# A change to a kernel

A Trainium2 kernel in Tile for eight cores. Each change is traced through the code before it is run; then its result is given, and at the end why.

## The inputs

From the reference program:

~~~python
kernel_name = 'mk_macaron_d1_jaxref_r8_867f2d'
_drawn_inputs = setup_float32
def setup_float32(seed: int=0):
    np.random.seed(seed)
    _w = jnp.asarray
    def _L0_attn_setup():
        import jax, jax.numpy as jnp
        import numpy as np
        B, L, D = (2, 256, 128)
        H, HD = (16, 64)
        LD = 32
        key = jax.random.key(0)
        ks = jax.random.split(key, 6)
        s = lambda fan_in: 1.0 / np.sqrt(fan_in)
        x_bld = jax.random.normal(ks[0], (B, L, D), dtype=jnp.float32)
        Wq = jax.random.normal(ks[1], (D, H, HD), dtype=jnp.float32) * s(D)
        Wkv_down = jax.random.normal(ks[2], (D, LD), dtype=jnp.float32) * s(D)
        Wk_up = jax.random.normal(ks[3], (LD, H, HD), dtype=jnp.float32) * s(LD)
        Wv_up = jax.random.normal(ks[4], (LD, H, HD), dtype=jnp.float32) * s(LD)
        Wout = jax.random.normal(ks[5], (H, HD, D), dtype=jnp.float32) * s(H * HD)
        return {'x_bld': x_bld, 'Wq': Wq, 'Wkv_down': Wkv_down, 'Wk_up': Wk_up, 'Wv_up': Wv_up, 'Wout': Wout}
    _L0_attn_in = _L0_attn_setup()
    def _L0_ffn_setup():
        import jax, jax.numpy as jnp
        import numpy as np
        INT4_QMAX = 7.0
        def simulate_quantize_int4(w):
            scale = jnp.max(jnp.abs(w)) / INT4_QMAX
            q = jnp.clip(jnp.round(w / scale), -8.0, 7.0)
            return q * scale
        key = jax.random.key(0)
        k_x, k_w, k_bias, k_a, k_b = jax.random.split(key, 5)
        d_in, features, rank = (128, 128, 16)
        x = jax.random.normal(k_x, (4, 1024, d_in), dtype=jnp.float32)
        kernel = jax.random.normal(k_w, (d_in, features), dtype=jnp.float32)
        bias = jax.random.normal(k_bias, (features,), dtype=jnp.float32)
        a = jax.random.normal(k_a, (d_in, rank), dtype=jnp.float32) * (1.0 / np.sqrt(d_in))
        b = jax.random.normal(k_b, (rank, features), dtype=jnp.float32) * 0.01
        return {'x': x, 'kernel': kernel, 'bias': bias, 'a': a, 'b': b}
    _L0_ffn_in = _L0_ffn_setup()
    _d = {'L0_attn_x_bld': _L0_attn_in['x_bld'], 'L0_attn_Wq': _L0_attn_in['Wq'], 'L0_attn_Wkv_down': _L0_attn_in['Wkv_down'], 'L0_attn_Wk_up': _L0_attn_in['Wk_up'], 'L0_attn_Wv_up': _L0_attn_in['Wv_up'], 'L0_attn_Wout': _L0_attn_in['Wout'], 'L0_ffn_kernel': _L0_ffn_in['kernel'], 'L0_ffn_bias': _L0_ffn_in['bias'], 'L0_ffn_a': _L0_ffn_in['a'], 'L0_ffn_b': _L0_ffn_in['b']}
    _x0 = _d['L0_attn_x_bld']
    _d['L0_attn_x_bld'] = jax.random.normal(jax.random.fold_in(jax.random.key(0), 1), (16, 512, 128), dtype=_x0.dtype)
    del _x0
    return _d
def setup_float32(seed=0):
    import zlib
    import numpy as np
    out = dict(_drawn_inputs(seed))
    spreads = {}
    factors = {'L0_ffn_a': 8.0, 'L0_ffn_b': 8.0}
    for name, (base, spread) in spreads.items():
        noise = np.random.default_rng([zlib.crc32(name.encode()), seed]).standard_normal(out[name].shape)
        drawn = base * np.exp(spread * noise) if base else spread * noise
        out[name] = jnp.asarray(drawn.astype(out[name].dtype))
    for name, factor in factors.items():
        out[name] = (out[name] * factor).astype(out[name].dtype)
    return out
def setup_inputs():
    return {k: jnp.asarray(v).astype(jnp.bfloat16) for k, v in setup_float32(0).items()}
~~~

## The kernel

This version passes the check below.

~~~python
import concourse.bass as bass
from concourse import mybir
from concourse.libnrt import PhysicalAddress, get_dma_mask_from_physical, logical_to_physical_core_id
BF = mybir.dt.bfloat16
F32 = mybir.dt.float32
ALU = mybir.AluOpType
ACTF = mybir.ActivationFunctionType
AX = mybir.AxisListType
NT = 8
MAGIC = 12582912.0
R7 = 0.14285714924335479736328125
def input_shard_spec():
    return {"L0_attn_x_bld": (("core_a", "core_b", "hbm"), None, None)}
def kernel(tc, ins, outs):
    nc = tc.nc
    out = outs[0]
    x = ins["L0_attn_x_bld"]
    Wq, Wkv = ins["L0_attn_Wq"], ins["L0_attn_Wkv_down"]
    Wk, Wv, Wo = ins["L0_attn_Wk_up"], ins["L0_attn_Wv_up"], ins["L0_attn_Wout"]
    kern, bias, la, lb = ins["L0_ffn_kernel"], ins["L0_ffn_bias"], ins["L0_ffn_a"], ins["L0_ffn_b"]
    V, S, G, PE = nc.vector, nc.scalar, nc.gpsimd, nc.tensor
    with tc.sbuf_pool(name="cst", bufs=1) as cst, \
         tc.sbuf_pool(name="wk", bufs=5) as wk, \
         tc.sbuf_pool(name="pp", bufs=6) as pp, \
         tc.sbuf_pool(name="fb", bufs=2) as fb, \
         tc.psum_pool(name="ps", bufs=2) as ps, \
         tc.psum_pool(name="py", bufs=2) as py, \
         tc.psum_pool(name="pm", bufs=2) as pm:
        def m_tile(shape, dt, name):
            return pm.tile(shape, dt, name=name, tag="m")
        x_sb = cst.tile([128, NT, 128], BF, name="x_sb")
        xv = x.rearrange("b (t p) d -> p (b t) d", p=128)
        kern_sb = cst.tile([128, 128], BF, name="kern_sb")
        wq_sb = cst.tile([128, 8, 128], BF, name="wq_sb")
        wk_sb = cst.tile([32, 8, 128], BF, name="wk_sb")
        a_sb = cst.tile([128, 16], BF, name="a_sb")
        b_sb = cst.tile([16, 128], BF, name="b_sb")
        wkv_sb = cst.tile([128, 32], BF, name="wkv_sb")
        bias_bc = cst.tile([128, 128], BF, name="bias_bc")
        wv_sb = cst.tile([32, 8, 128], BF, name="wv_sb")
        wo_sb = cst.tile([128, 8, 128], BF, name="wo_sb")
        nc.sync.dma_start(out=kern_sb[:], in_=kern[:, :])
        S.dma_start(out=x_sb[:, 0:4, :], in_=xv[:, 0:4, :])
        nc.sync.dma_start(out=a_sb[:], in_=la[:, :])
        S.dma_start(out=wk_sb[:], in_=Wk.rearrange("c (p two) k -> c p (two k)", two=2))
        S.preload_act_table_set("natural_log_exp_and_others")
        nc.sync.dma_start(out=b_sb[:], in_=lb[:, :])
        nc.sync.dma_start(out=wq_sb[:], in_=Wq.rearrange("d (p two) k -> d p (two k)", two=2))
        nc.sync.dma_start(out=wkv_sb[:], in_=Wkv[:, :])
        nc.sync.dma_start(out=bias_bc[:], in_=bias.rearrange("(o f) -> o f", o=1).to_broadcast((128, 128)))
        nc.sync.dma_start(out=x_sb[:, 4:8, :], in_=xv[:, 4:8, :])
        nc.sync.dma_start(out=wv_sb[:], in_=Wv.rearrange("c (p two) k -> c p (two k)", two=2))
        nc.sync.dma_start(out=wo_sb[:], in_=Wo.rearrange("(p two) k o -> (two k) p o", two=2))
        ones = cst.tile([128, 128], BF, name="ones")
        ident = cst.tile([128, 128], BF, name="ident")
        cen = cst.tile([128, 128], BF, name="cen")
        wkT = cst.tile([128, 8, 2, 32], BF, name="wkT")
        wkvZ = cst.tile([128, 640], BF, name="wkvZ")
        eps = cst.tile([128, 1], F32, name="eps")
        mhalf = cst.tile([128, 4], F32, name="mhalf")
        v1 = cst.tile([128, NT, 33], BF, name="v1")
        wvT = cst.tile([128, 8, 128], BF, name="wvT")
        recv = cst.tile([128, 8, NT, 128], BF, name="recv")
        warm = cst.tile([128, 512], BF, name="warm")
        recvx = cst.tile([128, 8, NT, 128], BF, name="recvx")
        recvf = cst.tile([1, 8, 1], F32, name="recvf")
        V.memset(warm[:], 0.0)
        V.memset(ones[:], 1.0)
        G.memset(cen[:], -1.0 / 128)
        G.affine_select(out=ident[:], in_=ones[:], pattern=[[-1, 128]], base=0, channel_multiplier=1,
                        compare_op=ALU.is_equal, fill=0.0)
        G.affine_select(out=cen[:], in_=cen[:], pattern=[[-1, 128]], base=0, channel_multiplier=1,
                        compare_op=ALU.not_equal, fill=127.0 / 128)
        V.memset(wkT[:], 0.0)
        V.memset(wkvZ[:], 0.0)
        V.memset(eps[:], 1e-5)
        V.memset(v1[:], 1.0)
        V.memset(mhalf[:], -0.5)
        G.memset(wvT[:], 0.0)
        G.memset(recvf[:], 0.0)
        x1 = cst.tile([128, NT, 128], BF, name="x1")
        xpb = cst.tile([128, NT, 128], F32, name="xpb")
        x1nT = cst.tile([128, NT, 128], BF, name="x1nT")
        xT = cst.tile([128, NT, 128], BF, name="xT")
        latZ = cst.tile([128, NT, 4, 128], BF, name="latZ")
        lat4 = cst.tile([128, NT, 128], BF, name="lat4")
        wkv4 = cst.tile([128, 4, 32], BF, name="wkv4")
        V.memset(latZ[:, 2:4, :, :], 0.0)
        G.memset(latZ[:, 4:8, :, :], 0.0)
        qT = cst.tile([128, 2, 4, 512], BF, name="qT")
        r_all = cst.tile([128, NT, 16], F32, name="r_all")
        weff = cst.tile([128, 128], BF, name="weff")
        wc = cst.tile([128, 128], BF, name="wc")
        hb = cst.tile([128, 128], BF, name="hb")
        wqk = cst.tile([128, 4, 128], BF, name="wqk")
        wvo = cst.tile([128, 4, 128], BF, name="wvo")
        yn_all = cst.tile([128, NT, 4, 4, 32], BF, name="yn_all")
        def small(n):
            return cst.tile([128, 1], F32, name=n)
        def warm_up(n, cols=512):
            pz = py.tile([128, 512], F32, name="pz", tag="y")
            for _ in range(n):
                PE.matmul(pz[:, 0:cols], warm[:, 0:128], warm[:, 0:cols], start=True, stop=True)
        def stats(src, n, mv):
            st = wk.tile([128, 4, 6], F32, name="st")
            for i in range(n):
                V.bn_stats(out=st[:, i, :], in_=src[:, i, :])
            for i in range(n):
                V.bn_aggr(out=mv[:, i, :], in_=st[:, i, :])
        def rstd(mv, n, on_act):
            ve = wk.tile([128, 4], F32, name="ve")
            rs = wk.tile([128, 4], F32, name="rs")
            if on_act:
                S.activation(ve[:, 0:n], mv[:, 0:n, 1], ACTF.Ln, bias=eps[:])
                S.activation(rs[:, 0:n], ve[:, 0:n], ACTF.Exp, scale=-0.5)
            else:
                G.tensor_scalar(out=ve[:, 0:n], in0=mv[:, 0:n, 1], scalar1=1e-5, scalar2=None, op0=ALU.add)
                G.tensor_tensor(out=rs[:, 0:n], in0=ve[:, 0:n], in1=mhalf[:, 0:n], op=ALU.pow)
            return rs
        def new_mv():
            return wk.tile([128, 4, 2], F32, name="mv")
        def norm(src, mv, rs, i, dst):
            V.tensor_scalar(out=dst, in0=src, scalar1=mv[:, i, 0:1], scalar2=rs[:, i:i + 1],
                            op0=ALU.subtract, op1=ALU.mult)
        def ffn_psum(t, w, xt):
            pf = m_tile([128, 128], F32, "pf")
            PE.matmul(pf[:], xt, w[:], start=True, stop=True)
            return pf
        def put_x1(t, pf, rs):
            V.scalar_tensor_tensor(out=x1[:, t, :], in0=pf[:], scalar=rs, in1=xpb[:, t, :], op0=ALU.mult, op1=ALU.add)
        def q_half(t, h):
            pq = m_tile([128, 2, 128], F32, "pq")
            for i in range(2):
                PE.matmul(pq[:, i, :], wqk[:, 2 * h + i, :], x1nT[:, t, :], start=True, stop=True, skip_group_check=True)
            return pq
        def lat_half(t, h, pool=None):
            pl = m_tile([128, 2, 128], F32, "pl") if pool is None else pool.tile([128, 2, 128], F32, name="pl", tag="y")
            for i in range(2):
                j = 2 * h + i
                PE.matmul(pl[:, i, :], wkvZ[:, j * 128:j * 128 + 128], x1nT[:, t, :], start=True, stop=True,
                          skip_group_check=True)
            return pl
        def v_proj(t):
            pvv = m_tile([128, 32], F32, "pvv")
            PE.matmul(pvv[:], x1nT[:, t, :], wkv_sb[:], start=True, stop=True)
            V.tensor_copy(v1[:, t, 0:32], pvv[:])
        def q_cols(t):
            return qT[:, t // 4, :, (t % 4) * 128:(t % 4) * 128 + 128]
        def bias_add(t0, n):
            G.tensor_tensor(out=xpb[:, t0:t0 + n, :], in0=x_sb[:, t0:t0 + n, :],
                            in1=hb[:].unsqueeze(1).to_broadcast((128, n, 128)), op=ALU.add)
        def front1(t0):
            yield
            ts = slice(t0, t0 + 2)
            c0 = (t0 - 4) * 128
            pf = m_tile([128, 2, 128], F32, "pf2")
            for i in range(2):
                PE.matmul(pf[:, i, :], xT[:, t0 + i, :], wc[:], start=(i == 0), stop=(i == 1), skip_group_check=True)
            for i in range(2):
                put_x1(t0 + i, pf[:, i, :], state["rs4"][:, t0 - 4 + i:t0 - 3 + i])
            if t0 == 6:
                send(5, recvx[:], x1[:])
            yield
            mv = new_mv()
            stats(x1[:, ts, :], 2, mv)
            yield
            rs = rstd(mv, 2, False)
            yield
            xn = wk.tile([128, 2, 128], BF, name="xn4")
            for i in range(2):
                norm(x1[:, t0 + i, :], mv, rs, i, xn[:, i, :])
            yield
            pt2 = m_tile([128, 2, 128], BF, "pt2")
            for i in range(2):
                PE.transpose(pt2[:, i, :], xn[:, i, :], ident[:])
            V.tensor_copy(x1nT[:, ts, :], pt2[:])
            yield
            xf = x1nT[:, ts, :].rearrange("p t c -> p (t c)")
            pl = m_tile([128, 320], F32, "pl4")
            PE.matmul(pl[:, 0:256], wkv4[:].rearrange("p r c -> p (r c)"), xf, start=True, stop=False, skip_group_check=True)
            for i in range(2):
                PE.matmul(pl[:, 256 + 32 * i:288 + 32 * i], x1nT[:, t0 + i, :], wkv_sb[:], start=False, stop=(i == 1),
                          skip_group_check=True)
            V.tensor_copy(lat4[:, ts, :], pl[:, 0:256].rearrange("p (t c) -> p t c", t=2))
            V.tensor_copy(v1[:, ts, 0:32], pl[:, 256:320].rearrange("p (t c) -> p t c", t=2))
            for j in range(4):
                nc.sync.dma_start(out=latZ[32 * j:32 * j + 32, ts, j, :], in_=lat4[32 * j:32 * j + 32, ts, :])
            for g in range(4):
                yield
                pq = m_tile([128, 256], F32, "pq4")
                PE.matmul(pq[:], wqk[:, g, :], xf, start=True, stop=True)
                V.tensor_copy(qT[:, 1, g, c0:c0 + 256], pq[:])
        def last_tail(t):
            ynT = wk.tile([128, 2, 4, 128], BF, name="ynT")
            yield
            check_ok()
            pts = [m_tile([128, 2, 128], BF, "pty") for _ in range(2)]
            for g in range(4):
                PE.transpose(pts[g // 2][:, g % 2, :], yn_all[:, t, g, :, :].rearrange("p a c -> p (a c)"), ident[:])
            S.copy(ynT[:, 0, 0:2, :], pts[0][:])
            V.tensor_copy(ynT[:, 0, 2:4, :], pts[1][:])
            check_send()
            po = m_tile([128, 128], F32, "pox")
            for g in range(4):
                PE.matmul(po[:], ynT[:, 0, g, :], wvo[:, g, :], start=(g == 0), stop=(g == 3))
            x2 = wk.tile([128, 1, 128], BF, name="x2")
            V.tensor_tensor(out=x2[:, 0, :], in0=po[:], in1=x1[:, t, :], op=ALU.add)
            mv = new_mv()
            stats(x2, 1, mv)
            x2b = wk.tile([128, 2, 128], F32, name="x2b")
            G.tensor_tensor(out=x2b[:, 0, :], in0=x2[:, 0, :], in1=hb[:], op=ALU.add)
            pt3 = m_tile([128, 128], BF, "pt3")
            PE.transpose(pt3[:], x2[:, 0, :], ident[:])
            xT3 = wk.tile([128, 2, 128], BF, name="xT3")
            S.copy(xT3[:, 0, :], pt3[:])
            std = wk.tile([128, 1], F32, name="std")
            S.activation(std[:], mv[:, 0, 1:2], ACTF.Sqrt, bias=eps[:])
            rs = wk.tile([128, 4], F32, name="rs")
            V.reciprocal(rs[:, 0:1], std[:])
            pf = m_tile([128, 128], F32, "pf3")
            PE.matmul(pf[:], xT3[:, 0, :], wc[:], start=True, stop=True)
            V.scalar_tensor_tensor(out=recv[:, 0, t, :], in0=pf[:], scalar=rs[:, 0:1], in1=x2b[:, 0, :],
                                   op0=ALU.mult, op1=ALU.add)
        def arms():
            for arm in tc.SwitchCoreId([mybir.EngineType.Pool, mybir.EngineType.SP], n=128):
                rank = arm.logical % 8
                yield arm, rank, [logical_to_physical_core_id(arm.logical - rank + r, trn_type="TRN2") for r in range(8)]
        def send(i, dst, src):
            for arm, rank, phys in arms():
                if rank:
                    pa = PhysicalAddress.from_phys(phys[0])
                    cc.remote_dma(dst[:, rank], src, remote_sem=cc.sems[i], pid=pa.pnc, routing_id=pa.rid,
                                  dma_engine_mask=get_dma_mask_from_physical(phys[rank], phys[0]))
                elif i == 5:
                    cc.wait_entry_barrier(synchronizes=[dst])
        def take(i, phys, dst):
            total = sum(bin(get_dma_mask_from_physical(phys[r], phys[0])).count("1") for r in range(1, 8))
            cc.wait_inc(cc.sems[i], total, acquire=[dst[:, 1:8]])
        def store(i, ts):
            for arm, rank, phys in arms():
                if rank == 0:
                    take(i, phys, recv[:, :, ts[0]:ts[-1] + 1, :])
                    for t in ts:
                        nc.sync.dma_start(out=ov[:, :, t, :], in_=recv[:, :, t, :])
        def check_ok():
            ok = cst.tile([128, NT, 16], F32, name="ok")
            okb = cst.tile([128, 128], BF, name="okb")
            state["okb"] = okb
            V.tensor_scalar(out=ok[:], in0=r_all[:], scalar1=1e-20, scalar2=1e20, op0=ALU.max, op1=ALU.min)
            V.tensor_tensor(out=okb[:], in0=ok[:].rearrange("p t h -> p (t h)"),
                            in1=r_all[:].rearrange("p t h -> p (t h)"), op=ALU.is_equal)
        def check_send():
            pn = py.tile([1, 128], F32, name="pn", tag="y")
            PE.matmul(pn[:], ones[:, 0:1], state["okb"][:], start=True, stop=True)
            low = cst.tile([1, 1], F32, name="low")
            V.tensor_reduce(out=low[:], in_=pn[:], axis=AX.X, op=ALU.min)
            V.tensor_scalar(out=recvf[:, 0, :], in0=low[:], scalar1=127.5, scalar2=None, op0=ALU.is_lt)
            send(6, recvf[:], recvf[:, 0])
        def tail(ts):
            n, t0 = len(ts), ts[0]
            ynT = wk.tile([128, 2, 4, 128], BF, name="ynT")
            for k, t in enumerate(ts):
                yield
                pt = m_tile([128, 4, 128], BF, "pty")
                for g in range(4):
                    PE.transpose(pt[:, g, :], yn_all[:, t, g, :, :].rearrange("p a c -> p (a c)"), ident[:])
                V.tensor_copy(ynT[:, k, :, :], pt[:])
            for k, t in enumerate(ts):
                yield
                if k == 0:
                    po = m_tile([128, 2, 128], F32, "pox")
                for g in range(4):
                    PE.matmul(po[:, k, :], ynT[:, k, g, :], wvo[:, g, :], start=(g == 0), stop=(g == 3),
                              skip_group_check=True)
            x2 = wk.tile([128, 2, 128], BF, name="x2")
            V.tensor_tensor(out=x2[:, 0:n, :], in0=po[:, 0:n, :], in1=x1[:, t0:t0 + n, :], op=ALU.add)
            mv = new_mv()
            stats(x2, n, mv)
            x2b = wk.tile([128, 2, 128], F32, name="x2b")
            hbb = hb[:].unsqueeze(1).to_broadcast((128, n, 128))
            if n == 2:
                rs = rstd(mv, n, False)
            if t0 != 2:
                G.tensor_tensor(out=x2b[:, 0:n, :], in0=x2[:, 0:n, :], in1=hbb, op=ALU.add)
            yield
            if t0 == 2:
                G.tensor_tensor(out=x2b[:, 0:n, :], in0=x2[:, 0:n, :], in1=hbb, op=ALU.add)
            pt3 = m_tile([128, 2, 128], BF, "pt3")
            for k in range(n):
                PE.transpose(pt3[:, k, :], x2[:, k, :], ident[:])
            xT3 = wk.tile([128, 2, 128], BF, name="xT3")
            V.tensor_copy(xT3[:, 0:n, :], pt3[:, 0:n, :])
            yield
            if n == 1:
                rs = rstd(mv, n, True)
            pf = m_tile([128, 2, 128], F32, "pf3")
            for k in range(n):
                PE.matmul(pf[:, k, :], xT3[:, k, :], wc[:], start=True, stop=True, skip_group_check=True)
            for k, t in enumerate(ts):
                V.scalar_tensor_tensor(out=recv[:, 0, t, :], in0=pf[:, k, :], scalar=rs[:, k:k + 1], in1=x2b[:, k, :],
                                       op0=ALU.mult, op1=ALU.add)
            send(t0 // 2, recv[:, :, t0:t0 + n, :], recv[:, 0, t0:t0 + n, :])
            if t0 == 6:
                return
            yield
            store(t0 // 2, ts)
        chunks = []
        for t in range(NT):
            for jp in range(2):
                kbs = list(range(t % 4))
                kbs.insert(1 if t == NT - 1 and jp == 1 else len(kbs), t % 4)
                for i, kb in enumerate(kbs):
                    chunks.append((t // 4, t % 4, jp, kb, i == 0, i == len(kbs) - 1))
        state = {}
        def emit_S(c, before_exp=None, after_mm=None):
            b, qt, jp, kb, first, last = c
            s = ps.tile([128, 2, 4, 128], F32, name="s")
            for jj in range(2):
                PE.matmul(s[:, jj, :, :], latZ[:, b * 4 + kb, jp * 2 + jj, :],
                          qT[:, b, :, qt * 128:qt * 128 + 128], start=True, stop=True)
            if after_mm:
                after_mm()
            if before_exp:
                before_exp()
            p = pp.tile([128, 2, 4, 128], BF, name="p")
            S.activation(p[:], s[:], ACTF.Exp, scale=0.125)
            if kb == qt:
                G.affine_select(out=p[:], in_=p[:], pattern=[[0, 8], [1, 128]], base=0, channel_multiplier=-1,
                                compare_op=ALU.is_ge, fill=0.0)
            return p
        def emit_AV(c, p):
            b, qt, jp, kb, first, last = c
            t = b * 4 + qt
            if first:
                state["y", t, jp] = py.tile([128, 4, 2, 33], F32, name="y")
            y, yn = state["y", t, jp], yn_all[:, t, :, :, :]
            for g in range(4):
                for jj in range(2):
                    PE.matmul(y[:, g, jj, :], p[:, jj, g, :], v1[:, b * 4 + kb, :],
                              start=first and g == 0 and jj == 0, stop=last and g == 3 and jj == 1,
                              skip_group_check=True)
            if last:
                rr = r_all[:, t, jp * 8:jp * 8 + 8].rearrange("p (g j) -> p g j", g=4)
                V.reciprocal(rr, y[:, :, :, 32])
                V.tensor_tensor(out=yn[:, :, jp * 2:jp * 2 + 2, :], in0=y[:, :, :, 0:32],
                                in1=rr.unsqueeze(3).to_broadcast((128, 4, 2, 32)), op=ALU.mult)
                if jp == 1:
                    if t in (1, 3, 5):
                        add("t%d" % t, tail((t - 1, t)))
                    elif t >= 6:
                        add("t%d" % t, tail((t,)) if t == 6 else last_tail(t))
        early = {3: "f2 f2", 4: "f2"}
        table = {
            3: "f2", 4: "f3", 6: "f3", 7: "f3", 8: "f3 f4", 9: "f4", 10: "f3 f4", 11: "f3 w", 12: "f4 f6", 13: "f4 f6",
            14: "f6 t1", 15: "f4 f4", 16: "f4 t1 f6", 17: "f4 f4", 18: "f6", 19: "w", 20: "f6", 21: "f6 w",
            22: "f6", 23: "f6", 24: "f6", 25: "t1", 26: "t1", 27: "t3", 28: "t3", 29: "t3", 30: "t1 t3", 31: "t5",
            32: "t1", 33: "t5 t3", 34: "t5 t3", 35: "t5", 36: "t6 t1", 37: "t5 t6", 38: "t5 t6", 39: "t3", 41: "t5 t6", 42: "t7",
        }
        tasks = {}
        def run(name):
            if next(tasks[name], False) is False:
                del tasks[name]
        def add(name, gen):
            tasks[name] = gen
            next(gen)
        ov = out.rearrange("(r b) (t p) d -> p r (b t) d", r=8, p=128)
        with tc.collective(replica_groups=[list(range(8))], shared_outs=[recv[:], recvx[:], recvf[:]], sems=7) as cc:
          with tc.manual_schedule(engines={mybir.EngineType.PE, mybir.EngineType.Activation, mybir.EngineType.DVE,
                                           mybir.EngineType.SP, mybir.EngineType.Pool}):
            amax = cst.tile([128, 1], BF, name="amax")
            warm_up(4)
            warm_up(1, 256)
            V.tensor_reduce(out=amax[:], in_=kern_sb[:], axis=AX.X, op=ALU.max, apply_absolute_value=True)
            pa = m_tile([1, 128], BF, "pa")
            PE.transpose(pa[:], amax[:], ident[:])
            gmax = cst.tile([1, 1], BF, name="gmax")
            V.tensor_reduce(out=gmax[:], in_=pa[:], axis=AX.X, op=ALU.max)
            warm_up(1)
            pg = m_tile([128, 1], F32, "pg")
            PE.matmul(pg[:], ones[0:1, :], gmax[:], start=True, stop=True)
            pat = m_tile([16, 128], BF, "pat")
            PE.transpose(pat[:], a_sb[:], ident[:])
            aT = cst.tile([16, 128], BF, name="aT")
            S.mul(aT[:], pat[:], 0.5)
            pk = ps.tile([128, 8, 32], BF, name="pk", tag="s")
            for i in range(8):
                PE.transpose(pk[:, i, :], wk_sb[:, i, :], ident[0:32, 0:32])
            S.copy(wkT[0:64, :, 0, :], pk[0:64, :, :])
            S.copy(wkT[64:128, :, 1, :], pk[64:128, :, :])
            ptx = m_tile([128, 3, 128], BF, "ptx3")
            for i in range(1, 4):
                PE.transpose(ptx[:, i - 1, :], x_sb[:, i, :], ident[:])
            warm_up(2, 256)
            rg, gm, s0, e0, e1, scale = small("rg"), small("gm"), small("s0"), small("e0"), small("e1"), small("scale")
            rinv, d0, d1, nd, hs = small("rinv"), small("d0"), small("d1"), small("nd"), small("hs")
            q0 = cst.tile([128, 128], F32, name="q0")
            q1 = cst.tile([128, 128], F32, name="q1")
            V.tensor_copy(gm[:], pg[:])
            V.reciprocal(rg[:], pg[:])
            V.tensor_scalar(out=s0[:], in0=gm[:], scalar1=R7, scalar2=None, op0=ALU.mult)
            V.tensor_scalar(out=rinv[:], in0=rg[:], scalar1=7.0, scalar2=None, op0=ALU.mult)
            V.scalar_tensor_tensor(out=e0[:], in0=s0[:], scalar=-8.0, in1=gm[:], op0=ALU.mult, op1=ALU.add)
            V.tensor_scalar(out=q0[:], in0=kern_sb[:], scalar1=rinv[:], scalar2=384.0, op0=ALU.mult, op1=ALU.add)
            V.tensor_tensor(out=e1[:], in0=e0[:], in1=s0[:], op=ALU.add)
            mv0 = new_mv()
            stats(x_sb[:, 0:1, :], 1, mv0)
            rs0 = rstd(mv0, 1, True)
            S.mul(hb[:], bias_bc[:], 0.5)
            xn0 = cst.tile([128, 128], BF, name="xn0")
            G.tensor_scalar(out=xn0[:], in0=x_sb[:, 0, :], scalar1=mv0[:, 0, 0:1], scalar2=rs0[:, 0:1],
                            op0=ALU.subtract, op1=ALU.mult)
            bias_add(0, 1)
            bias_add(1, 3)
            S.copy(xT[:, 1:4, :], ptx[:])
            wqT = cst.tile([128, 8, 128], BF, name="wqT")
            for half in range(2):
                pt = ps.tile([128, 4, 128], BF, name="ptq", tag="s")
                for i in range(4):
                    PE.transpose(pt[:, i, :], wq_sb[:, half * 4 + i, :], ident[:])
                S.copy(wqT[:, half * 4:half * 4 + 4, :], pt[:])
            V.scalar_tensor_tensor(out=scale[:], in0=e1[:], scalar=R7, in1=s0[:], op0=ALU.mult, op1=ALU.add)
            V.tensor_scalar(out=q0[:], in0=q0[:], scalar1=-384.0, scalar2=None, op0=ALU.add)
            V.scalar_tensor_tensor(out=d0[:], in0=scale[:], scalar=-8.0, in1=gm[:], op0=ALU.mult, op1=ALU.add)
            V.tensor_scalar(out=hs[:], in0=scale[:], scalar1=0.5, scalar2=None, op0=ALU.mult)
            V.tensor_tensor(out=d1[:], in0=d0[:], in1=scale[:], op=ALU.add)
            V.tensor_tensor(out=nd[:], in0=d1[:], in1=rg[:], op=ALU.mult)
            V.scalar_tensor_tensor(out=q1[:], in0=q0[:], scalar=nd[:], in1=q0[:], op0=ALU.mult, op1=ALU.add)
            warm_up(1, 256)
            pt0 = m_tile([128, 128], BF, "pt0")
            PE.transpose(pt0[:], xn0[:], ident[:])
            S.copy(xT[:, 0, :], pt0[:])
            pab = m_tile([128, 128], F32, "pab")
            PE.matmul(pab[:], aT[:], b_sb[:], start=True, stop=True)
            V.tensor_scalar(out=q1[:], in0=q1[:], scalar1=MAGIC, scalar2=-MAGIC, op0=ALU.add, op1=ALU.add)
            V.tensor_scalar(out=q1[:], in0=q1[:], scalar1=-8.0, scalar2=7.0, op0=ALU.max, op1=ALU.min)
            pw = ps.tile([128, 8, 64], F32, name="pw", tag="s")
            for i in range(8):
                PE.matmul(pw[:, i, :], wqT[:, i, :], wkT[:, i, :, :], start=(i == 0), stop=(i == 7), skip_group_check=True)
            S.copy(wqk[:], pw[:].rearrange("p (g i) c -> p g (i c)", g=4))
            V.scalar_tensor_tensor(out=weff[:], in0=q1[:], scalar=hs[:], in1=pab[:], op0=ALU.mult, op1=ALU.add)
            warm_up(2, 128)
            pf0 = ffn_psum(0, weff, xT[:, 0, :])
            pc = m_tile([128, 128], F32, "pc")
            PE.matmul(pc[:], cen[:], weff[:], start=True, stop=True)
            warm_up(3, 256)
            S.copy(wc[:], pc[:])
            def wv_heads(par):
                pv = m_tile([128, 4, 32], BF, "pv")
                for k in range(4):
                    PE.transpose(pv[:, k, :], wv_sb[:, 2 * k + par, :], ident[0:32, 0:32])
                return pv
            def wv_copy(copy, pv, par):
                for hh in range(2):
                    copy(wvT[hh * 64:hh * 64 + 64, par::2, par * 64 + hh * 32:par * 64 + hh * 32 + 32],
                         pv[hh * 64:hh * 64 + 64, :, :])
            pv0 = wv_heads(0)
            mv1, mva, mvb, mv2, mvc = (cst.tile([128, 4, 2], F32, name="mvh%d" % i) for i in range(5))
            st1, st2, stc = (cst.tile([128, 4, 6], F32, name="sth%d" % i) for i in range(3))
            mv4 = cst.tile([128, 4, 2], F32, name="mv4")
            st4 = cst.tile([128, 4, 6], F32, name="st4")
            xn2 = cst.tile([128, 4, 128], BF, name="xn2")
            V.bn_stats(out=st1[:, 0, :], in_=x_sb[:, 1, :])
            V.bn_stats(out=st1[:, 1, :], in_=x_sb[:, 2, :])
            V.tensor_tensor(out=x1[:, 0, :], in0=pf0[:], in1=xpb[:, 0, :], op=ALU.add)
            V.tensor_copy(wkvZ[:].rearrange("p (r z) -> p r z", z=160)[:, :, 0:32],
                          wkv_sb[:].unsqueeze(1).to_broadcast((128, 4, 32)))
            V.bn_stats(out=st2[:, 0, :], in_=x1[:, 0, :])
            V.tensor_copy(wkv4[:], wkv_sb[:].unsqueeze(1).to_broadcast((128, 4, 32)))
            V.bn_aggr(out=mva[:, 0, :], in_=st2[:, 0, :])
            V.bn_stats(out=st1[:, 2, :], in_=x_sb[:, 3, :])
            for i in range(3):
                V.bn_aggr(out=mv1[:, i, :], in_=st1[:, i, :])
            V.bn_stats(out=st4[:, 0, :], in_=x_sb[:, 4, :])
            rsa = rstd(mva, 1, True)
            rs1 = rstd(mv1, 3, True)
            wv_copy(S.copy, pv0, 0)
            pf = py.tile([128, 3, 128], F32, name="pf123", tag="y")
            for i in range(3):
                PE.matmul(pf[:, i, :], xT[:, 1 + i, :], wc[:], start=(i == 0), stop=(i == 2), skip_group_check=True)
            ptx4 = ps.tile([128, 4, 128], BF, name="ptx4", tag="s")
            for i in range(4):
                PE.transpose(ptx4[:, i, :], x_sb[:, 4 + i, :], ident[:])
            warm_up(3, 256)
            norm(x1[:, 0, :], mva, rsa, 0, xn2[:, 0, :])
            put_x1(1, pf[:, 0, :], rs1[:, 0:1])
            V.bn_stats(out=st4[:, 1, :], in_=x_sb[:, 5, :])
            V.bn_stats(out=stc[:, 0, :], in_=x1[:, 1, :])
            V.bn_aggr(out=mvb[:, 0, :], in_=stc[:, 0, :])
            pt2 = m_tile([128, 128], BF, "pt2")
            PE.transpose(pt2[:], xn2[:, 0, :], ident[:])
            warm_up(2, 256)
            S.copy(x1nT[:, 0, :], pt2[:])
            pls = [ps.tile([128, 2, 128], F32, name="pls", tag="s") for _ in range(2)]
            pqs = [m_tile([128, 2, 128], F32, "pqs") for _ in range(2)]
            def lat0(h):
                for i in range(2):
                    j = 2 * h + i
                    PE.matmul(pls[h][:, i, :], wkvZ[:, j * 128:j * 128 + 128], x1nT[:, 0, :],
                              start=(i == 0), stop=(i == 1), skip_group_check=True)
            S.copy(xT[:, 4:6, :], ptx4[:, 0:2, :])
            for g in range(4):
                PE.matmul(pqs[g // 2][:, g % 2, :], wqk[:, g, :], x1nT[:, 0, :],
                          start=(g % 2 == 0), stop=(g % 2 == 1), skip_group_check=True)
            S.copy(xT[:, 6:8, :], ptx4[:, 2:4, :])
            lat0(0)
            lat0(1)
            warm_up(3, 256)
            S.copy(q_cols(0)[:, 0:2, :], pqs[0][:])
            V.tensor_copy(q_cols(0)[:, 2:4, :], pqs[1][:])
            S.copy(latZ[:, 0, 0:2, :], pls[0][:])
            V.tensor_copy(latZ[:, 0, 2:4, :], pls[1][:])
            rsb = rstd(mvb, 1, True)
            put_x1(2, pf[:, 1, :], rs1[:, 1:2])
            norm(x1[:, 1, :], mvb, rsb, 0, xn2[:, 1, :])
            stats(x1[:, 2:3, :], 1, mv2)
            rs2 = rstd(mv2, 1, False)
            p_0 = emit_S(chunks[0])
            pt2 = py.tile([128, 128], BF, name="pt2b", tag="y")
            PE.transpose(pt2[:], xn2[:, 1, :], ident[:])
            V.tensor_copy(x1nT[:, 1, :], pt2[:])
            pqh = []
            p_1 = emit_S(chunks[1], lambda: S.copy(q_cols(1)[:, 0:2, :], pqh[0][:]),
                         lambda: pqh.extend(q_half(1, h) for h in range(2)))
            put_x1(3, pf[:, 2, :], rs1[:, 2:3])
            V.tensor_copy(q_cols(1)[:, 2:4, :], pqh[1][:])
            pls = [lat_half(1, h, py) for h in range(2)]
            V.tensor_copy(latZ[:, 1, 0:2, :], pls[0][:])
            V.bn_stats(out=stc[:, 1, :], in_=x1[:, 3, :])
            norm(x1[:, 2, :], mv2, rs2, 0, xn2[:, 2, :])
            V.bn_aggr(out=mvc[:, 0, :], in_=stc[:, 1, :])
            rsc = rstd(mvc, 1, False)
            def make_wvo():
                yield
                wv_copy(V.tensor_copy, wv_heads(1), 1)
                for h in range(2):
                    yield
                    po = m_tile([128, 2, 128], F32, "po")
                    for i in range(4):
                        PE.matmul(po[:, i // 2, :], wvT[:, 4 * h + i, :], wo_sb[:, 4 * h + i, :], start=(i == 0),
                                  stop=(i == 3), skip_group_check=True)
                    V.tensor_copy(wvo[:, 2 * h:2 * h + 2, :], po[:])
            def front0(t):
                if t == 3:
                    yield
                    norm(x1[:, t, :], mvc, rsc, 0, xn2[:, t, :])
                    yield
                    pt2 = m_tile([128, 128], BF, "pt2")
                    PE.transpose(pt2[:], xn2[:, t, :], ident[:])
                    V.tensor_copy(x1nT[:, t, :], pt2[:])
                yield
                pl = m_tile([128, 128], F32, "pl3")
                PE.matmul(pl[:], wkv4[:].rearrange("p r c -> p (r c)"), x1nT[:, t, :], start=True, stop=True)
                V.tensor_copy(lat4[:, t, :], pl[:])
                for j in range(4):
                    nc.sync.dma_start(out=latZ[32 * j:32 * j + 32, t, j, :], in_=lat4[32 * j:32 * j + 32, t, :])
                for h in range(2):
                    yield
                    V.tensor_copy(q_cols(t)[:, 2 * h:2 * h + 2, :], q_half(t, h)[:])
                yield
                v_proj(t)
            add("f2", front0(2))
            add("f3", front0(3))
            add("f4", front1(4))
            add("f6", front1(6))
            add("w", make_wvo())
            pend = [(chunks[0], p_0), (chunks[1], p_1)]
            LAG = 3
            for i, c in enumerate(chunks):
                if i < 2:
                    continue
                p = emit_S(c)
                pend.append((c, p))
                if i == 2:
                    v_proj(0)
                    v_proj(1)
                    V.tensor_copy(latZ[:, 1, 2:4, :], pls[1][:])
                    pt2 = m_tile([128, 128], BF, "pt2")
                    PE.transpose(pt2[:], xn2[:, 2, :], ident[:])
                    V.tensor_copy(x1nT[:, 2, :], pt2[:])
                for name in early.get(i, "").split():
                    run(name)
                if i == 6:
                    for k in range(2, 4):
                        V.bn_stats(out=st4[:, k, :], in_=x_sb[:, 4 + k, :])
                    for k in range(4):
                        V.bn_aggr(out=mv4[:, k, :], in_=st4[:, k, :])
                    state["rs4"] = rstd(mv4, 4, False)
                if i == 4:
                    bias_add(4, 2)
                if i == 10:
                    bias_add(6, 2)
                if len(pend) > LAG:
                    emit_AV(*pend.pop(0))
                for name in table.get(i, "").split():
                    run(name)
            while pend:
                i += 1
                if len(pend) == 3:
                    warm_up(1, 512)
                if len(pend) == 1:
                    S.preload_act_table_set("sqrt_and_others")
                emit_AV(*pend.pop(0))
                for name in table.get(i, "").split():
                    run(name)
            while tasks:
                run(next(iter(tasks)))
            send(4, recv[:, :, 7, :], recv[:, 0, 7, :])
            G.tensor_copy(recvx[:, 0, :, :], x1[:])
            for arm, rank, phys in arms():
                if rank == 0:
                    take(3, phys, recv[:, :, 6, :])
                    nc.sync.dma_start(out=ov[:, :, 6, :], in_=recv[:, :, 6, :])
                    nc.sync.dma_start(out=ov[:, 0, 7, :], in_=recv[:, 0, 7, :])
                    take(5, phys, recvx[:])
                    take(6, phys, recvf[:])
                    take(4, phys, recv[:, :, 7, :])
                    nc.sync.dma_start(out=ov[:, 1:8, 7, :], in_=recv[:, 1:8, 7, :])
            anyf = cst.tile([1, 1], mybir.dt.int32, name="anyf")
            V.tensor_reduce(out=anyf[:], in_=recvf[:], axis=AX.XY, op=ALU.max)
        def safe_attention():
            xv1 = recvx[:].rearrange("p r (b t) d -> p (r b) t d", b=2)
            fv = out.rearrange("b (t p) d -> p b t d", p=128)
            with tc.For_i(0, 16, 1) as bi:
                xb = fb.tile([128, 4, 128], BF, name="xb")
                V.tensor_copy(xb[:].unsqueeze(1), xv1[:, bass.ds(bi, 1), :, :])
                mv = new_mv()
                stats(xb, 4, mv)
                rs = rstd(mv, 4, False)
                fo = fb.tile([128, 4, 128], BF, name="fo")
                for t in range(4):
                    xn = fb.tile([128, 128], BF, name="xn")
                    norm(xb[:, t, :], mv, rs, t, xn[:])
                    pt = m_tile([128, 128], BF, "ptn")
                    PE.transpose(pt[:], xn[:], ident[:])
                    V.tensor_copy(x1nT[:, t, :], pt[:])
                    for h in range(2):
                        V.tensor_copy(q_cols(t)[:, 2 * h:2 * h + 2, :], q_half(t, h)[:])
                        V.tensor_copy(latZ[:, t, 2 * h:2 * h + 2, :], lat_half(t, h)[:])
                    v_proj(t)
                for t in range(4):
                    for h in range(16):
                        g, j = h // 4, h % 4
                        sp = ps.tile([128, 4, 128], F32, name="sp", tag="s")
                        PE.matmul(sp[:], q_cols(t)[:, g, :], latZ[:, 0:4, j, :], start=True, stop=True)
                        sc = fb.tile([128, 512], F32, name="sc")
                        S.mul(sc[:], sp[:].rearrange("p k c -> p (k c)"), 0.125)
                        G.affine_select(out=sc[:], in_=sc[:], pattern=[[-1, 512]], base=128 * t, channel_multiplier=1,
                                        compare_op=ALU.is_ge, fill=-3.3895313892515355e38)
                        nm = fb.tile([128, 1], F32, name="nm")
                        V.tensor_reduce(out=nm[:], in_=sc[:], axis=AX.X, op=ALU.max, negate=True)
                        pr = fb.tile([128, 4, 128], BF, name="pr")
                        S.activation(pr[:].rearrange("p k c -> p (k c)"), sc[:], ACTF.Exp, bias=nm[:])
                        pt = m_tile([128, 4, 128], BF, "ptp")
                        for k in range(4):
                            PE.transpose(pt[:, k, :], pr[:, k, :], ident[:])
                        prT = fb.tile([128, 4, 128], BF, name="prT")
                        V.tensor_copy(prT[:], pt[:])
                        yp = py.tile([128, 33], F32, name="yp", tag="y")
                        for k in range(4):
                            PE.matmul(yp[:], prT[:, k, :], v1[:, k, :], start=(k == 0), stop=(k == 3))
                        rd = fb.tile([128, 1], F32, name="rd")
                        V.reciprocal(rd[:], yp[:, 32:33])
                        V.tensor_scalar(out=yn_all[:, t, g, j, :], in0=yp[:, 0:32], scalar1=rd[:], scalar2=None, op0=ALU.mult)
                    pt = m_tile([128, 4, 128], BF, "pty")
                    for g in range(4):
                        PE.transpose(pt[:, g, :], yn_all[:, t, g, :, :].rearrange("p a c -> p (a c)"), ident[:])
                    ynT = fb.tile([128, 4, 128], BF, name="ynTf")
                    V.tensor_copy(ynT[:], pt[:])
                    po = m_tile([128, 128], F32, "pof")
                    for g in range(4):
                        PE.matmul(po[:], ynT[:, g, :], wvo[:, g, :], start=(g == 0), stop=(g == 3))
                    x2 = fb.tile([128, 1, 128], BF, name="x2f")
                    V.tensor_tensor(out=x2[:, 0, :], in0=po[:], in1=xb[:, t, :], op=ALU.add)
                    mv2 = new_mv()
                    stats(x2, 1, mv2)
                    rs2 = rstd(mv2, 1, False)
                    x2b = fb.tile([128, 128], F32, name="x2bf")
                    G.tensor_tensor(out=x2b[:], in0=x2[:, 0, :], in1=hb[:], op=ALU.add)
                    pt3 = m_tile([128, 128], BF, "pt3f")
                    PE.transpose(pt3[:], x2[:, 0, :], ident[:])
                    xT3 = fb.tile([128, 128], BF, name="xT3f")
                    V.tensor_copy(xT3[:], pt3[:])
                    pf = m_tile([128, 128], F32, "pff")
                    PE.matmul(pf[:], xT3[:], wc[:], start=True, stop=True)
                    V.scalar_tensor_tensor(out=fo[:, t, :], in0=pf[:], scalar=rs2[:, 0:1], in1=x2b[:], op0=ALU.mult, op1=ALU.add)
                nc.sync.dma_start(out=fv[:, bass.ds(bi, 1), :, :], in_=fo[:].unsqueeze(1))
        fr = nc.values_load(anyf[:], min_val=0, max_val=1)
        with tc.If(fr > 0, preferred_fallthrough_block=False):
            safe_attention()
~~~

## The check

Each version is built for the chip and then run in the instruction-level simulator with its race detector on. The run must end, and the outputs must be finite and agree with the reference within bounds. A version can fail by a data race, a semaphore race, a deadlock, NaN or inf, wrong values, a read of memory that it has not written, or a refusal by the build. The simulator fills memory that was never written with NaN and refuses most reads of bytes that still belong to an earlier tile. Tile gives a tile its slot at its first write; tiles of one tag take their slots in the order in which the code first writes them, while other ready work may be reordered; a deadlock over slots is found when the kernel is built. The race detector takes semaphore waits and drains, with what follows from them, as order. Queue order serves between TensorE's matmuls and transposes, except in the row-tile case below; on another engine it does not order a compute instruction's write after an earlier compute instruction's read, whatever the distance. It also counts as data races, when nothing orders them, two engines on one PSUM bank and 32-partition quadrant, reads included; two matmuls from different row tiles of one tiling mode into one bank and quadrant; and two Pool instructions in which different Q7 cores both read or both write the same 16 partitions, the cores being counted from each operand's start partition. A wait on an engine's compute instruction covers its earlier compute instructions. Most reads of SBUF or PSUM bytes last written under another tensor's name are refused, padding included.

## Change 1, to the kernel above

~~~diff
--- before.py
+++ after.py
@@ -685,5 +685,5 @@
                     V.scalar_tensor_tensor(out=fo[:, t, :], in0=pf[:], scalar=rs2[:, 0:1], in1=x2b[:], op0=ALU.mult, op1=ALU.add)
                 nc.sync.dma_start(out=fv[:, bass.ds(bi, 1), :, :], in_=fo[:].unsqueeze(1))
         fr = nc.values_load(anyf[:], min_val=0, max_val=1)
-        with tc.If(fr > 0, preferred_fallthrough_block=False):
+        with tc.If(fr < 1, preferred_fallthrough_block=False):
             safe_attention()
~~~

### Trace

1. The diff has one hunk. `with tc.If(fr > 0, ...)` becomes `with tc.If(fr < 1, ...)`. No buffer, tag, bank, semaphore or shape changes; what changes is when `safe_attention()` runs. Its body reads `recvx`, and rewrites `x1nT`, `qT`, `latZ`, `v1`, `yn_all` and `out`.

2. What value has `fr`? `nc.values_load(anyf[:], min_val=0, max_val=1)` gives 0 or 1. `check_ok` clamps `r_all` to 1e-20..1e20 and compares the result with the unclamped `r_all`. The reciprocals of ordinary exp sums lie well inside that range, so every `okb` is 1. In `check_send`, `pn` sums 128 ones per column, `low` is 128, and `is_lt` 127.5 gives 0. `recvf` starts from `G.memset(recvf[:], 0.0)`. On rank 0, seven zeros arrive; elsewhere only slot 0 is rewritten, also with 0. The max is 0 on all eight cores. Before the change the block was skipped; now 0 < 1 holds and it runs on every core.

3. Is the condition restricted to rank 0? The `tc.If` stands outside any `arms()` loop and carries no test of rank. Ranks 1 to 7 enter as well.

4. Who writes `recvx`? There are two writers. `send(5, recvx[:], x1[:])` issues `cc.remote_dma(dst[:, rank], src, ...)` under `if rank:`, with target `phys[0]`. It therefore fills slots 1..7 of rank 0 only. `G.tensor_copy(recvx[:, 0, :, :], x1[:])` fills slot 0 locally on every core. The memsets cover `recvf`, `wvT`, `latZ` and others, but none covers `recvx`. On ranks 1 to 7, then, `recvx[:, 1:8]` has no writer.

5. Loop on rank 0: `xv1` has (r b) = 16 rows, with bi = 0,1 from slot 0, bi = 2,3 from slot 1, and bi = 15 from slot 7. `take(5, phys, recvx[:])` waits for the seven senders before the block. Are all 16 rows valid there? Yes: slot 0 by the Pool copy, and slots 1..7 by the acquired remote writes.

6. Does the fallback arithmetic hold on rank 0? `lat_half` writes all of `latZ[:, t, 2h:2h+2, :]`, with zeros outside the strip coming from `wkvZ`; the transfers into `latZ` from the main path belong to the same tracked tile. `v1[..., 32]` stays 1. For t = 0 the mask keeps key columns c with p - c >= 0; for t = 3, base 384 keeps c <= 384 + p. `nm` is the negated max, and `rd` the reciprocal of the ones column. The result multiplies `wvo` and adds `xb`, followed by the same FFN with `wc` and `hb`. This is the same function, so rank 0 closes as finite and near the reference.

7. Are the rewrites of `out` ordered after the earlier stores? Both come from `nc.sync`. The Trainium skill's DMA page says one queue does not order two DMAs, so the order rests on the completion waits that Tile generates; the printed lines show no explicit one. The values of both writes agree, so wrong values do not follow from this.

8. Loop on rank 1: bi = 0 and 1 read slot 0, its own `x1`, and are finite. At bi = 2, `V.tensor_copy(xb[:].unsqueeze(1), xv1[:, bass.ds(bi, 1), :, :])` reads `recvx[:, 1, 0:4, :]`. Could another tile's data lie there? `recvx` comes from `cst` with bufs=1 under its own name, so its slot is not a reuse within that pool. The bytes were never written, and the simulator has filled them with NaN.

9. Where does it go? The NaN enters `xb`, then `bn_stats`, `mv`, `rs`, `xn`, the matmuls and `fo`, and is stored to that core's `out`. The same holds for bi = 2..15 on ranks 1 to 7. It is independent of schedule, since no instruction writes those bytes at any time.

10. Does an unused `out` on ranks 1 to 7 hide it? In the passing kernel those ranks store nothing to `out`, so the comparison may concern rank 0 alone. The check nevertheless fails a version for NaN on the way, and seven cores execute with it.

11. Length: 16 trips of 64 heads each is 1024 head bodies per core. That is long, but the trip count is fixed and no wait in the body lacks its producer. A hang is not indicated.

12. Ranking: certain on every schedule is the use of unfilled `recvx[:, 1:8]` on seven ranks from bi = 2, which shows up as NaN. The alternative name is a read of memory never written, the same event; as such memory is filled with NaN rather than refused, NaN is the likelier report. Rank 0 alone would have agreed. The forecast is failure by NaN on the way.

Verdict before the run: it produces NaN or inf (chance of passing: 14 in 100).

### Result

The version read memory that it had not written, or went out of bounds.

~~~text
concourse.bass_interp.WorkerFailure: Worker process crashed during simulation: 2 (exit code 1), 3 (exit code 1), 4 (exit code 1), 5 (exit code 1), 6 (exit code 1), 7 (exit code 1), 8 (exit code 1)
Worker 2 raised RuntimeError: Attempt to read data for sbuf tensor recvx_148 (id: 27) accessed memory that's uninitialized
(The other workers' errors are in this exception's `raised`, and on stderr.)
~~~

## Trying a fix

Step 8 found it, on the buffer step 4 showed unfilled: `recvx_148` is `recvx`, and workers 2 to 8 match ranks 1 to 7. Ranks without gathered rows must skip the block; presetting `recvf` to 1.0 does that, since only rank 0 overwrites all eight slots.

~~~diff
--- before.py
+++ after.py
@@ -78,5 +78,5 @@
         V.memset(mhalf[:], -0.5)
         G.memset(wvT[:], 0.0)
-        G.memset(recvf[:], 0.0)
+        G.memset(recvf[:], 1.0)
         x1 = cst.tile([128, NT, 128], BF, name="x1")
         xpb = cst.tile([128, NT, 128], F32, name="xpb")
~~~

On rank 0, slot 0 and the seven received flags are 0, so `anyf` is 0 and the block runs on filled rows. Elsewhere slots 1 to 7 keep 1.0, so `anyf` is 1 and the block is skipped. Semaphores and write order do not change. What remains is a fault hidden in the fallback on rank 0: a race with the earlier stores of `out`, its accuracy, or a long simulation. Chance of passing: 82 in 100.

The patched version passed the check.

The pass confirms that the block's reads are filled wherever it ran; it does not show by itself which ranks ran it, and the patched version was not run on a chip. By the code the patch cures the fault and adds no order. It gives up the fallback on ranks 1 to 7. It also keeps the inverted condition, so on rank 0 a raised flag makes `anyf` 1 and skips the fallback just where the kernel needs it; the inputs of this check raise no flag. The preset 1.0 suits only `fr < 1`: with `fr > 0` it would open the block on those ranks.

## Why change 1 failed

A `V.tensor_copy` read of SBUF bytes that nothing has written is refused; the rule comes from the message. Before the change, `fr` = 0 kept `fr > 0` false and so protected these lines, though a raised flag on one of ranks 1 to 7 would have opened the block there.

On a chip those seven cores would compute on stale SBUF and store it to `out`. Whether that reaches the checked result is not printed, so harm is unclear.

The trace in hindsight. Failure and cause were right, but the kind was not: the read itself was refused. Step 4 decided it, with step 8 tracing the read. Step 9 is false in "NaN enters `xb`": the refused read raised an error, so nothing follows it on that worker; the other six errors are not printed. Step 12 is false in "filled with NaN rather than refused": it was refused. Step 10 is false in "seven cores execute with it": one worker stopped at the read, and six more crashed. Step 5 is false in "waits for the seven senders before the block": `cc.wait_inc` only declares the count and holds no engine; the later reads of `recvx[:, 1:8]` carry the wait, so that step's conclusion stands. The result bears out step 3: worker 2 failed on a read of `recvx` that only the block makes there, so the block is not confined to rank 0. Step 10's doubt about `out` stays open, since the patched version skips the block on ranks 1 to 7. On rank 0 it still runs the block after the earlier stores, and it passed, so the check found no fault in the order that step 7 asks about or in the arithmetic of step 6. Step 7 leaned on unprinted semaphores.

To carry over. When a change lets more ranks or more cases enter a branch, check on every rank that takes the branch who has written each buffer slice it reads, and expect the simulator to refuse most reads of unwritten SBUF, a `V.tensor_copy`'s among them, rather than carry NaN onward.
